# A change to a kernel

A Trainium2 kernel in raw Bass. Each change is traced through the code before it is run; then its result is given, and at the end why.

## The inputs

From the reference program:

~~~python
kernel_name = 'mk_xattn_ffn_d1_seqx_r8_f7d9f7'
~~~

The reference program's inputs, by name, type and shape:

~~~text
x: float32 [4, 256, 256]
ctx_1024: float32 [4, 256, 128]
L0_xattn_in_proj_w: float32 [256, 128]
L0_xattn_conv_w: float32 [256, 4]
L0_xattn_conv_b: float32 [256]
L0_xattn_x_proj_w: float32 [40, 256]
L0_xattn_dt_proj_w: float32 [256, 8]
L0_xattn_dt_proj_b: float32 [256]
L0_xattn_A_log: float32 [256, 16]
L0_xattn_D: float32 [256]
L0_ffn_gate_w: float32 [256, 8]
L0_ffn_w1: float32 [8, 256, 128]
L0_ffn_b1: float32 [8, 128]
L0_ffn_w2: float32 [8, 128, 256]
L0_ffn_b2: float32 [8, 256]
L0_ffn_shared_w1: float32 [256, 256]
L0_ffn_shared_b1: float32 [256]
L0_ffn_shared_w2: float32 [256, 256]
L0_ffn_shared_b2: float32 [256]
~~~

## The kernel

This version passes the check below. Parts that the changes do not touch are left out, as marked.

~~~python
import math
from contextlib import ExitStack
import concourse.bass as bass
from concourse import mybir
F32 = mybir.dt.float32
F32R = mybir.dt.float32r
BF16 = mybir.dt.bfloat16
U32 = mybir.dt.uint32
ALU = mybir.AluOpType
ACT = mybir.ActivationFunctionType
P = 128
LN_EPS = 1e-5
def mamba_xattn_moe_ffn(
    nc: bass.Bass,
    x_in: bass.AP,
    ctx_in: bass.AP,
    in_proj_w: bass.AP,
    conv_w: bass.AP,
    conv_b: bass.AP,
    x_proj_w: bass.AP,
    dt_proj_w: bass.AP,
    dt_proj_b: bass.AP,
# ... lines 23 to 34 left out
):
    B, L, DI = x_in.shape
    DM = ctx_in.shape[2]
    DC = conv_w.shape[1]
    DR = dt_proj_w.shape[1]
    DS = A_log.shape[1]
    NE, D, H = w1.shape
    CH = DI // P
    LT = L // P
    T = B * LT
    PAIRS = B // 2
    BP = B // PAIRS
    W = BP * L
    TP = T // PAIRS
    UNITS = DS * CH
    SUMS = (DS, DS - 2)
    SH = shared_w1.shape[1]
    HC = NE + SH // P
    PAD = DC - 1
    LP = L + PAD + 1
    assert DM == P and D == DI and H == P and W == 512 and CH == 2 and LT == 2
    BC = 2 * DS
    assert BC == 32
    XR = 3 * BC + DR
    with ExitStack() as ctx:
        def sb(name, shape, dt=F32):
            return ctx.enter_context(nc.sbuf_tensor(name, shape, dt))
        def sem(name):
            return ctx.enter_context(nc.semaphore(name))
        NA, NC, ND, NH, NP = 4, 3, 3, 3, 5
        NHID = 4
# ... lines 66 to 80 left out
        xp_nat = sb("xp_nat", [DR + BC, DI])
        xpT = sb("xpT", [P, CH, XR])
        dt_nat = sb("dt_nat", [P, CH, P])
        dtT = sb("dtT", [P, CH, P])
        skip = dt_nat
        ident = sb("ident", [P, P])
        selector = sb("selector", [3 * BC, BC], BF16)
        u = sb("u", [P, PAIRS, CH, W])
        sz = sb("sz", [P, PAIRS, CH, W])
        minus_half = sb("minus_half", [P, T])
        zstat = sb("zstat", [P, T, 6])
        zmv = sb("zmv", [P, T, 2])
        zrstd = sb("zrstd", [P, T])
# ... lines 94 to 112 left out
        xf = ctx_nat[:].rearrange("p (t r) d -> p t (r d)", r=2)
        xfT = sb("xfT", [P, 2, CH, T * P], F32R)
# ... lines 115 to 131 left out
        hc = w_up[:].rearrange("p c j h -> p (c j h)")[:, 0:NP * W].rearrange("p (s w) -> p s w", w=W)
# ... lines 133 to 138 left out
        bank = [ctx.enter_context(nc.psum_tensor(f"bank{i}", [P, 512], F32)) for i in range(8)]
# ... lines 140 to 174 left out
        h_xfT = sem("h_xfT")
        s_hidh = sem("s_hidh")
# ... lines 177 to 185 left out
        s_u = sem("s_u")
# ... lines 187 to 202 left out
        s_delta = sem("s_delta")
# ... lines 204 to 212 left out
        s_hc = sem("s_hc")
        s_y = sem("s_y")
        s_yf = sem("s_yf")
        s_tail = sem("s_tail")
        s_yT = sem("s_yT")
        s_x2 = sem("s_x2")
        s_nst = sem("s_nst")
        s_nmv = sem("s_nmv")
        s_nr = sem("s_nr")
        s_xf = sem("s_xf")
        s_xfT = sem("s_xfT")
        s_xfTe = sem("s_xfTe")
        s_lg = sem("s_lg")
        s_lgT = sem("s_lgT")
        s_lgTe = sem("s_lgTe")
        s_lge = sem("s_lge")
        s_mx = sem("s_mx")
        s_mi = sem("s_mi")
# ... lines 231 to 236 left out
        k_skip = sem("k_skip")
        s_nmr = sem("s_nmr")
        s_up = sem("s_up")
# ... lines 240 to 246 left out
        def as_rows(v):
            return v.rearrange("(c p) -> c p", p=P)
        def chans(v):
            return v.rearrange("(c p) k -> p c k", p=P)
        def batches(ap):
            return ap.rearrange("p (b l) -> p b l", b=BP)
        def conv_out(q, c):
            return p_sum[0][c] if q == 0 else (bank[4], p_m)[c]
        def ctx_out(q):
            return (p_b[0], p_c[1])[q]
        def dt_out(q, c):
            return p_b[c] if q == 0 else (bank[4], p_m)[c]
        def misc(q, g):
            return ((bank[5], bank[6]), (bank[4], bank[7]))[q][g]
        def groups_with(m):
            q, j = divmod(m, HC)
            return q * (NE + 1) + min(j, NE) + 1
        w_blocks = [(w_up[:, c, j:j + 5], w_ups[:, 0, c, j:j + 5], w_ups[:, 1, c, j:j + 5]) for j in (0, 5) for c in range(CH)]
        w_blocks += [(w_dn[:, j:j + 2], w_dns[:, 0, j:j + 2], w_dns[:, 1, j:j + 2]) for j in range(0, HC, 2)]
        UPS = 2 * CH
        def weights_low(engine, queue, k):
            raw, high, low = w_blocks[k]
            queue.wait_ge(h_up if k < UPS else h_dn, k + 1 if k < UPS else k + 1 - UPS)
            engine.tensor_tensor(low, raw, high.bitcast(F32), ALU.subtract).then_inc(e_up if k < UPS else e_dn, 1)
        last_n = hst[:, (PAIRS * DS - 1) % NH]
        assert (PAIRS * DS - 2) * CH % NP + CH <= NP
        def drive_factor(engine, queue, q, c):
            queue.wait_ge(s_delta, q * CH + c + 1)
            engine.tensor_tensor(du[:, q, c, :], delta[:, q, c, :], u[:, q, c, :], ALU.mult).then_inc(s_du, 1)
        block = ctx.enter_context(nc.Block())
        @block.sync
        def _(sp_):
            def load(dst, src, done):
                sp_.dma_start(dst, src).then_inc(done, 16)
            def load_ctx(q):
                load(ctx_nat[:, q * TP:(q + 1) * TP, :], ctx_tok[:, q * TP:(q + 1) * TP, :], l_ctx[q])
# ... lines 283 to 308 left out
        def _(pool):
# ... lines 310 to 316 left out
            for r in range(3):
                nc.gpsimd.affine_select(out=selector[:], in_=selector[:], compare_op=ALU.not_equal, fill=1.0,
                                        base=-BC * r, pattern=[[-1, BC]], channel_multiplier=1).then_inc(k_sel, 1)
                pool.wait_ge(k_sel, r + 1)
            nc.gpsimd.memset(minus_half[:], -0.5).then_inc(k_const, 1)
            nc.gpsimd.iota(experts[:], [[1, NE]], base=0, channel_multiplier=0,
                           allow_small_or_imprecise_dtypes=True).then_inc(k_const, 1)
            nc.gpsimd.memset(gates[:, :, NE:NE + 1], 1.0).then_inc(k_const, 1)
            for slot in decay:
                nc.gpsimd.memset(slot.rearrange("p c (b l) -> p (c b) l", b=BP)[:, :, 0:1], 0.0).then_inc(k_const, 1)
            nc.gpsimd.memset(e_base[:], math.e).then_inc(k_const, 1)
            pool.wait_ge(k_const, 2)
            def rstd(o, var, steps, done):
                nc.gpsimd.tensor_scalar(o, var, LN_EPS, None, ALU.add).then_inc(k_pool, 1)
                pool.wait_ge(k_pool, steps)
                nc.gpsimd.tensor_tensor(o, o, minus_half[:, 0:var.shape[1]], ALU.pow).then_inc(done, 1)
            for q in range(PAIRS):
                pool.wait_ge(s_zmv, (q + 1) * TP)
                rstd(zrstd[:, q * TP:(q + 1) * TP], zmv[:, q * TP:(q + 1) * TP, 1], 3 + q, s_zr)
            pool.wait_ge(s_aneg, 1)
            nc.gpsimd.tensor_scalar(aneg[:], aneg[:], -1.0, None, ALU.mult).then_inc(s_aneg, 1)
            for k in range(UPS):
                weights_low(nc.gpsimd, pool, k)
            pool.wait_ge(e_up, UPS)
            def gate_exp(q):
                pool.wait_ge(s_gd, q + 1)
                pool.wait_ge(k_const, 5 + NA)
                a, b = q * TP, (q + 1) * TP
                nc.gpsimd.tensor_tensor(ge[:, a:b], e_base[:], gd[:, a:b], ALU.pow).then_inc(s_ge, 1)
            def token_rstd(q):
                a, b = q * TP, (q + 1) * TP
                pool.wait_ge(s_nmv, b)
                rstd(nrstd[:, a:b], nmv[:, a:b, 1], 3 + PAIRS + q, s_nr)
            for q in range(PAIRS):
                for n in range(DS):
                    if q == 0 and n == 12:
                        drive_factor(nc.gpsimd, pool, 1, 0)
                    if q == 1 and n == 5:
                        token_rstd(0)
                    k = q * DS + n
                    if k == PAIRS * DS - 1:
                        break
                    for c in range(CH):
                        i = k * CH + c
                        if i == 0:
                            pool.wait_ge(s_first, 1)
                        else:
                            pool.wait_ge(s_h, k + 1)
                        pool.wait_ge(s_cbc, k + 1)
                        if i >= NP:
                            pool.wait_ge(s_y, i - NP + 1)
                        nc.gpsimd.tensor_tensor(hc[:, i % NP, :], hst[:, k % NH, c, :], c_bc[:, k % NC, :], ALU.mult).then_inc(s_hc, 1)
            gate_exp(0)
            for m in range(PAIRS * HC):
                if m == 5:
                    token_rstd(1)
                if m == HC + 1:
                    gate_exp(1)
                pool.wait_ge(s_hid32, m + 1)
                if m >= NHID:
                    pool.wait_ge(s_dn, 2 * groups_with(m - NHID))
                nc.gpsimd.tensor_tensor(hid_low[:, m % NHID, :], hid32[:, m % 2, :], hid_high[:, m % NHID, :].bitcast(F32),
                                        ALU.subtract).then_inc(s_hid, 1)
        @block.scalar
        def _(act):
# ... lines 382 to 385 left out
            act.wait_ge(t_ctx, 1)
            nc.scalar.copy(ctxT[:, 0, 0:BP, PAD:PAD + L], batches(ctx_out(0)[:])).then_inc(h_ctx, 1)
            for c in range(CH):
                act.wait_ge(t_taps, c + 1)
                nc.scalar.copy(w_tapsT[:, 0, c], p_sum[0][c][:].rearrange("p (k d) -> p k d", k=DC)).then_inc(h_taps, 1)
            def silu_u(q, c):
                act.wait_ge(s_xc, q * CH + c + 1)
                act.wait_ge(e_cols, 1)
                nc.scalar.activation(u[:, q, c, :], conv_out(q, c)[:], ACT.Silu, bias=cb[:, c:c + 1]).then_inc(s_u, 1)
            def silu_z(t):
                q = t // TP
                b, c = divmod(t - q * TP, LT)
                nc.scalar.activation(sz[:, q, c, b * L:(b + 1) * L], x[:, t, :], ACT.Silu, scale=zrstd[:, t:t + 1],
                                     bias=znmr[:, t:t + 1]).then_inc(s_sz, 1)
            def dt_rows(q):
                act.wait_ge(s_xd, q + 1)
                if q:
                    act.wait_ge(s_v, q * CH)
                nc.scalar.copy(xdt[3 * BC:XR, :], p_m[3 * BC:XR, :]).then_inc(s_xdt, 1)
            def softplus_abs(q, c):
                act.wait_ge(s_v, q * CH + c + 1)
                if q:
                    act.wait_ge(s_delta, c + 1)
                nc.scalar.activation(sp[:, c, :], dt_out(q, c)[:], ACT.Abs, bias=dtb[:, c:c + 1]).then_inc(s_abs, 1)
            def bc_high(q):
                nc.scalar.copy(bc3[:, q, :], p_m[0:3 * BC, :]).then_inc(s_hi, 1)
            def bc_middle(q):
                act.wait_ge(s_rest, q + 1)
                nc.scalar.copy(bc3[0:2 * BC, q, :], bc_rest[:]).then_inc(s_mid, 1)
            def positive(q, c):
                act.wait_ge(s_v, q * CH + c + 1)
                act.wait_ge(s_delta, c + 1)
                nc.scalar.activation(vpos[:, c, :], dt_out(q, c)[:], ACT.Relu, bias=dtb[:, c:c + 1]).then_inc(s_vpos, 1)
            def norm_scale(q):
                a = q * TP
                act.wait_ge(s_nmr, 1)
                for t in range(TP):
                    nc.scalar.activation(xf[:, t, :], x[:, a + t, :], ACT.Identity, scale=nrstd[:, a + t:a + t + 1],
                                         bias=nnmr[:, t:t + 1]).then_inc(s_xf, 1)
            def logits_out(q):
                act.wait_ge(s_lgT, q + 1)
                if q:
                    act.wait_ge(s_lg, q)
                nc.scalar.copy(lgT, misc(q, 1)[0:NE, :]).then_inc(s_lgTe, 1)
            def gatesT_out(q):
                act.wait_ge(s_gT, q + 1)
                act.wait_ge(s_tail, 2)
                nc.scalar.copy(gatesT[:, q * W:(q + 1) * W], misc(1, q)[0:NE + 1, :]).then_inc(s_gTe, 1)
            def softplus_exp(q, c):
                act.wait_ge(s_abs, q * CH + c + 1)
                nc.scalar.activation(sp[:, c, :], sp[:, c, :], ACT.Exp, scale=-1.0).then_inc(s_ex, 1)
            def softplus_log(q, c):
                act.wait_ge(s_ex, q * CH + c + 1)
                nc.scalar.activation(sp[:, c, :], sp[:, c, :], ACT.Ln, bias=1.0).then_inc(s_ln, 1)
            def weights_high(k):
                raw, high, low = w_blocks[k]
                act.wait_ge(l_dn, 32)
                nc.scalar.copy(high, raw).then_inc(h_dn, 1)
            def spread_C(q, n):
                k = q * DS + n
                act.wait_ge(s_C, k + 1)
                if k >= NC:
                    act.wait_ge(s_hc, (k - NC + 1) * CH)
                nc.scalar.copy(c_bc[:, k % NC, :], p_c[k % 2][:]).then_inc(s_cbc, 1)
            def xfT_out(q, c):
                act.wait_ge(s_xfT, q * CH + c + 1)
                nc.scalar.copy(xfT[:, 0, c, q * W:(q + 1) * W], misc(q, c)[:]).then_inc(h_xfT, 1)
            silu_u(0, 0)
            silu_u(0, 1)
            act.wait_ge(s_z, 1)
            for t in range(TP):
# ... lines 457 to 471 left out
            for q in range(PAIRS):
                for n in range(DS):
                    for c in range(CH):
                        k = q * DS + n
                        if n == 0:
                            act.wait_ge(s_delta, q * CH + c + 1)
                        if k >= NA:
                            act.wait_ge(s_h, k - NA + 1)
# ... lines 480 to 500 left out
                    if q == 1 and n in (1, 2, 3, 4, 5):
                        weights_high(UPS + n - 1)
                    if q == 1 and n == 9:
                        norm_scale(0)
                    if q == 1 and n in (12, 13):
                        xfT_out(0, n - 12)
            logits_out(0)
            nc.scalar.preload_act_table_set("silu_and_others")
            act.wait_ge(s_h, PAIRS * DS - NA + 1)
            for t in range(TP, T):
                silu_z(t)
            nc.scalar.preload_act_table_set("gelu_and_others")
            act.wait_ge(s_delta, PAIRS * CH)
            for q in range(PAIRS):
                for j in range(HC):
                    m = q * HC + j
                    act.wait_ge(s_up, m + 1)
                    if m >= NHID:
                        act.wait_ge(s_dn, 2 * groups_with(m - NHID))
                    nc.scalar.activation(hid_high[:, m % NHID, :], p_up[m % 3][:], ACT.Gelu, bias=b1T[:, j:j + 1]).then_inc(s_hidh, 1)
                    if m >= 2:
                        act.wait_ge(s_hid, m - 1)
                    nc.scalar.activation(hid32[:, m % 2, :], p_up[m % 3][:], ACT.Gelu, bias=b1T[:, j:j + 1]).then_inc(s_hid32, 1)
                    if q == 0 and j in (6, 7):
                        xfT_out(1, j - 6)
                    if (q, j) == (0, 9):
                        logits_out(1)
                    if (q, j) in ((0, 4), (1, 3)):
                        gatesT_out(q)
        @block.vector
        def _(dve):
            nc.vector.memset(dt_nat[:], 0.0).then_inc(k_zero, 1)
            dve.wait_ge(l_win, 32)
            for c in range(CH):
                for k in range(DC):
                    nc.vector.tensor_scalar(w_taps[:, c, k, :], w_in[:, c, :], cw[:, c, k:k + 1], None, ALU.mult).then_inc(s_taps, 1)
            def ctx_low(q):
                dve.wait_ge(h_ctx, q + 1)
                ours = slice(q * BP, (q + 1) * BP)
                nc.vector.tensor_tensor(ctxT[:, 1, ours, PAD:PAD + L], batches(ctx_out(q)[:]),
                                        ctxT[:, 0, ours, PAD:PAD + L].bitcast(F32), ALU.subtract).then_inc(e_ctx, 1)
            ctx_low(0)
            for c in range(CH):
                dve.wait_ge(h_taps, c + 1)
                nc.vector.tensor_tensor(w_tapsT[:, 1, c], p_sum[0][c][:].rearrange("p (k d) -> p k d", k=DC),
                                        w_tapsT[:, 0, c].bitcast(F32), ALU.subtract).then_inc(e_taps, 1)
            dve.wait_ge(t_xp, 1)
            xpt = p_c[0][:, 0:CH * (DR + BC)].rearrange("p (c r) -> p c r", c=CH)
# ... lines 549 to 554 left out
            def norm_z(q):
                a, b = q * TP, (q + 1) * TP
                dve.wait_ge(l_x[q], 16)
                for t in range(a, b):
                    nc.vector.bn_stats(zstat[:, t, :], x[:, t, :]).then_inc(s_zst, 1)
                for t in range(a, b):
                    dve.wait_ge(s_zst, t + 1)
                    nc.vector.bn_aggr(zmv[:, t, :], zstat[:, t, :]).then_inc(s_zmv, 1)
            def norm_z_offset(q):
                a, b = q * TP, (q + 1) * TP
                dve.wait_ge(s_zr, q + 1)
                nc.vector.scalar_tensor_tensor(znmr[:, a:b], zmv[:, a:b, 0], -1.0, zrstd[:, a:b], ALU.mult,
                                               ALU.mult).then_inc(s_z, 1)
            def bc_rests(q):
                dve.wait_ge(s_hi, q + 1)
                if q:
                    dve.wait_ge(s_bc3, q)
                nc.vector.tensor_tensor(bc_rest[:], p_m[0:2 * BC, :], bc3[0:2 * BC, q, :], ALU.subtract).then_inc(s_rest, 1)
            def bc_low(q):
                dve.wait_ge(s_mid, q + 1)
                third = bc3[BC:2 * BC, q, :]
                nc.vector.tensor_tensor(third, bc_rest[BC:2 * BC, :], third, ALU.subtract).then_inc(s_bc3, 1)
            def positive(q, c):
                dve.wait_ge(s_abs, q * CH + c + 1)
                nc.vector.tensor_scalar(vpos[:, c, :], dt_out(q, c)[:], dtb[:, c:c + 1], 0.0, ALU.add, ALU.max).then_inc(s_vpos, 1)
            def softplus_end(q, c):
                dve.wait_ge(s_ln, q * CH + c + 1)
                dve.wait_ge(s_vpos, q * CH + c + 1)
                nc.vector.tensor_tensor(delta[:, q, c, :], vpos[:, c, :], sp[:, c, :], ALU.add).then_inc(s_delta, 1)
            def drive(k):
                q, n = divmod(k, DS)
                if n == 0:
                    dve.wait_ge(s_du, (q + 1) * CH)
                dve.wait_ge(s_B, k + 1)
                if k >= ND:
                    dve.wait_ge(s_h, k - ND + 1)
                nc.vector.tensor_tensor(dbu[:, k % ND], du[:, q], p_b[n % 2][:].unsqueeze(1).to_broadcast([P, CH, W]),
                                        ALU.mult).then_inc(s_dbu, 1)
            def scan(k):
                dve.wait_ge(s_dbu, k + 1)
                dve.wait_ge(s_decay, (k + 1) * CH)
                if k >= NH:
                    dve.wait_ge(s_hc, (k - NH + 1) * CH)
                nc.vector.tensor_tensor_scan(*(slot.rearrange("p c w -> p (c w)") for slot in (
                    hst[:, k % NH], decay[k % NA], dbu[:, k % ND])), 0.0, ALU.mult, ALU.add).then_inc(s_h, 1)
            def drive_first(c):
                dve.wait_ge(s_du, c + 1)
                dve.wait_ge(s_B, 1)
                nc.vector.tensor_tensor(dbu[:, 0, c], du[:, 0, c], p_b[0][:], ALU.mult).then_inc((s_drive1, s_dbu)[c], 1)
            def scan_first(c):
                dve.wait_ge((s_drive1, s_dbu)[c], 1)
                dve.wait_ge(s_decay, c + 1)
                nc.vector.tensor_tensor_scan(hst[:, 0, c], decay[0][:, c], dbu[:, 0, c], 0.0, ALU.mult,
                                             ALU.add).then_inc((s_first, s_h)[c], 1)
            def finish_y(q):
                dve.wait_ge(s_y, sum(SUMS[:q + 1]) * CH)
                dve.wait_ge(s_sz, (q + 1) * TP)
                if q:
                    dve.wait_ge(s_yT, q * TP)
                for c in range(CH):
                    if q:
                        dve.wait_ge(s_tail, 2)
                        nc.vector.tensor_tensor(yt[:, c, :], p_sum[q][c][:], last_n[:, c, :], ALU.add).then_inc(s_tail, 1)
                        dve.wait_ge(s_tail, 3 + c)
                    nc.vector.tensor_tensor(yt[:, c, :], yt[:, c, :] if q else p_sum[q][c][:], sz[:, q, c, :],
                                            ALU.mult).then_inc(s_yf, 1)
            def last_product():
                n_last = PAIRS * DS - 1
                dve.wait_ge(s_cbc, n_last + 1)
                dve.wait_ge(s_h, n_last + 1)
                nc.vector.tensor_tensor(last_n, last_n, c_bc[:, n_last % NC, :].unsqueeze(1).to_broadcast([P, CH, W]),
                                        ALU.mult).then_inc(s_tail, 1)
            def last_sum():
                i = (PAIRS * DS - 2) * CH
                dve.wait_ge(s_hc, i + CH)
                dve.wait_ge(s_tail, 1)
                nc.vector.tensor_tensor(last_n, last_n, hc[:, i % NP:i % NP + CH, :], ALU.add).then_inc(s_tail, 1)
            def residual(q, g):
                t = q * TP + 2 * g
                dve.wait_ge(s_yT, t + 2)
                nc.vector.tensor_tensor(x[:, t:t + 2, :], x[:, t:t + 2, :], misc(q, g)[:].rearrange("p (t d) -> p t d", t=2),
                                        ALU.add).then_inc(s_x2, 1)
            def norm(q):
                a, b = q * TP, (q + 1) * TP
                dve.wait_ge(s_x2, b // 2)
                for t in range(a, b):
                    nc.vector.bn_stats(nstat[:, t, :], x[:, t, :]).then_inc(s_nst, 1)
                for t in range(a, b):
                    dve.wait_ge(s_nst, t + 1)
                    nc.vector.bn_aggr(nmv[:, t, :], nstat[:, t, :]).then_inc(s_nmv, 1)
            def norm_offset(q):
                a, b = q * TP, (q + 1) * TP
                dve.wait_ge(s_nr, q + 1)
                nc.vector.scalar_tensor_tensor(nnmr[:], nmv[:, a:b, 0], -1.0, nrstd[:, a:b], ALU.mult,
                                               ALU.mult).then_inc(s_nmr, 1)
            def norm_scale(q):
                a, b = q * TP, (q + 1) * TP
                dve.wait_ge(s_nr, q + 1)
                for t in range(a, b):
                    nc.vector.tensor_scalar(xf[:, t - a, :], x[:, t, :], nmv[:, t, 0:1], nrstd[:, t:t + 1], ALU.subtract,
                                            ALU.mult).then_inc(s_xf, 1)
            def xfT_low(q, c):
                dve.wait_ge(h_xfT, q * CH + c + 1)
                ours = slice(q * W, (q + 1) * W)
                nc.vector.tensor_tensor(xfT[:, 1, c, ours], misc(q, c)[:], xfT[:, 0, c, ours].bitcast(F32),
                                        ALU.subtract).then_inc(s_xfTe, 1)
            def top2(q):
                a, b = q * TP, (q + 1) * TP
                dve.wait_ge(s_lg, q + 1)
                nc.vector.tensor_copy(lg[:, a:b, :], misc(q, 1)[:, 0:TP * NE].rearrange("p (t e) -> p t e", t=TP)).then_inc(s_lge, 1)
                dve.wait_ge(s_lge, q + 1)
                for t in range(a, b):
                    nc.vector.max(mx[:, t, :], lg[:, t, :]).then_inc(s_mx, 1)
                for t in range(a, b):
                    dve.wait_ge(s_mx, t + 1)
                    nc.vector.max_index(mi[:, t, :], mx[:, t, :], lg[:, t, :]).then_inc(s_mi, 1)
                nc.vector.tensor_tensor(gd[:, a:b], mx[:, a:b, 1], mx[:, a:b, 0], ALU.subtract).then_inc(s_gd, 1)
                dve.wait_ge(s_mi, b)
                nc.vector.tensor_copy(mif[:, a:b, :], mi[:, a:b, 0:2]).then_inc(s_g, 1)
            def gate(q):
                a, b = q * TP, (q + 1) * TP
                g = 8 * q
                dve.wait_ge(s_ge, q + 1)
                nc.vector.tensor_scalar(gs[:, a:b], ge[:, a:b], 1.0, None, ALU.add).then_inc(s_g, 1)
                dve.wait_ge(s_g, g + 2)
                nc.vector.reciprocal(g12[:, a:b, 0], gs[:, a:b]).then_inc(s_g, 1)
                dve.wait_ge(s_g, g + 3)
                nc.vector.tensor_tensor(g12[:, a:b, 1], ge[:, a:b], g12[:, a:b, 0], ALU.mult).then_inc(s_g, 1)
                dve.wait_ge(k_const, 4)
                for r in range(2):
                    nc.vector.tensor_tensor(hot[:, a:b, r, :], experts[:].unsqueeze(1).to_broadcast([P, TP, NE]),
                                            mif[:, a:b, r:r + 1].to_broadcast([P, TP, NE]), ALU.is_equal).then_inc(s_g, 1)
                    dve.wait_ge(s_g, g + 5 + r)
                for r in range(2):
                    nc.vector.tensor_tensor(hot[:, a:b, r, :], hot[:, a:b, r, :],
                                            g12[:, a:b, r:r + 1].to_broadcast([P, TP, NE]), ALU.mult).then_inc(s_g, 1)
                dve.wait_ge(s_g, g + 8)
                nc.vector.tensor_tensor(gates[:, a:b, 0:NE], hot[:, a:b, 0, :], hot[:, a:b, 1, :], ALU.add).then_inc(s_gates, 1)
            norm_z(0)
            dve.wait_ge(e_cols, 1)
            for c in range(CH):
                nc.vector.tensor_scalar(skip[:, c], ident[:], dsk[:, c:c + 1], None, ALU.mult).then_inc(k_skip, 1)
            norm_z_offset(0)
            dve.wait_ge(l_gw, 16)
            nc.vector.tensor_copy(gws[:, 0], gw[:]).then_inc(h_gw, 1)
            dve.wait_ge(h_gw, 1)
            nc.vector.tensor_tensor(gws[:, 1], gw[:], gws[:, 0].bitcast(F32), ALU.subtract).then_inc(e_gw, 1)
            dve.wait_ge(t_ctx, 2)
            nc.vector.tensor_copy(ctxT[:, 0, BP:B, PAD:PAD + L], batches(ctx_out(1)[:])).then_inc(h_ctx, 1)
# ... lines 704 to 722 left out
            for q in range(PAIRS):
                for n in range(DS):
# ... lines 725 to 731 left out
                    if q == 0:
                        if n == 7:
                            bc_rests(1)
                        if n == 13:
                            bc_low(1)
                        if n in (10, 12):
                            softplus_end(1, n // 2 - 5)
                        if n == 14:
                            drive_factor(nc.vector, dve, 1, 1)
                    if q == 1:
                        if n == 2:
                            finish_y(0)
                        if n == 3:
                            residual(0, 0)
                            residual(0, 1)
                        if n == 4:
                            norm(0)
                        if n == 6:
                            norm_offset(0)
                        if n in (12, 13):
                            xfT_low(0, n - 12)
            last_product()
            weights_low(nc.vector, dve, UPS)
            top2(0)
            last_sum()
            weights_low(nc.vector, dve, UPS + 1)
            finish_y(1)
            gate(0)
            for q in range(PAIRS):
                dve.wait_ge(s_gates, q + 1)
                for j in range(NE + 1):
                    if q == 0 and j in (0, 4, 5):
                        weights_low(nc.vector, dve, UPS + 2 + max(j - 3, 0))
                    for t in range(TP):
                        m = (q * (NE + 1) + j) * 2 + t // 2
                        dve.wait_ge(s_dn, m + 1)
                        tile = q * TP + t
                        done = (q * (NE + 1) + j) * TP + t
                        if j:
                            dve.wait_ge(s_acc, done - TP + 1)
                        po = p_o[m % 3][:, (t % 2) * D:(t % 2 + 1) * D]
                        if j < NE:
                            nc.vector.scalar_tensor_tensor(x[:, tile, :], po, gates[:, tile, j:j + 1], x[:, tile, :],
                                                           ALU.mult, ALU.add).then_inc(s_acc, 1)
                        else:
                            nc.vector.tensor_tensor(x[:, tile, :], x[:, tile, :], po, ALU.add).then_inc(s_acc, 1)
                    if q == 0:
                        if j == 1:
                            residual(1, 0)
                            residual(1, 1)
                        if j == 2:
                            norm(1)
                        if j == 3:
                            norm_scale(1)
                        if j in (5, 6):
                            xfT_low(1, j - 5)
                        if j == 7:
                            top2(1)
                        if j == NE:
                            gate(1)
        @block.tensor
        def _(pe):
            def transpose(o, i):
                n = i.shape[0]
                return nc.tensor.transpose(o, i, ident[0:n, 0:n])
            def split_matmul(o, left, right, start=True, stop=True):
                nc.tensor.matmul(o, left[0], right[0], start=start, stop=False)
                nc.tensor.matmul(o, left[0], right[1], start=False, stop=False)
                return nc.tensor.matmul(o, left[1], right[0], start=False, stop=stop)
            def transpose_ctx(q):
                pe.wait_ge(l_ctx[q], 16)
                for t in range(TP):
                    last = transpose(ctx_out(q)[:, t * P:(t + 1) * P], ctx_nat[:, q * TP + t, :])
                last.then_inc(t_ctx, 1)
            pe.wait_ge(k_ident, 1)
            for _ in range(6):
                last = nc.tensor.matmul(p_m[:, 0:P], ident[:], ident[:], start=True, stop=True)
            last.then_inc(k_warm, 1)
            transpose_ctx(0)
            for c in range(CH):
                for k in range(DC):
                    pe.wait_ge(s_taps, c * DC + k + 1)
                    last = transpose(p_sum[0][c][:, k * P:(k + 1) * P], w_taps[:, c, k, :])
                last.then_inc(t_taps, 1)
            pe.wait_ge(l_xp, 16)
            for c in range(CH):
                last = transpose(p_c[0][:, c * (DR + BC):(c + 1) * (DR + BC)], xp_nat[:, c * P:(c + 1) * P])
            last.then_inc(t_xp, 1)
            pe.wait_ge(l_dt, 16)
            pe.wait_ge(l_vec, 80)
# ... lines 822 to 825 left out
            def convolve(q, c):
                pe.wait_ge(e_ctx, q + 1)
                pe.wait_ge(e_taps, c + 1)
                if q == 1 and c == 1:
                    pe.wait_ge(s_rest, 1)
                    pe.wait_ge(s_xdt, 1)
                ours = slice(q * BP, (q + 1) * BP)
                for k in range(DC):
                    last = split_matmul(conv_out(q, c)[:], [w_tapsT[:, r, c, k, :] for r in range(2)],
                                        [ctxT[:, r, ours, k:k + L] for r in range(2)], start=(k == 0), stop=(k == DC - 1))
                last.then_inc(s_xc, 1)
            def project(q):
                pe.wait_ge(s_u, (q + 1) * CH)
                if q == 0:
                    pe.wait_ge(e_xp, 4)
                    pe.wait_ge(e_cols, 1)
                for c in range(CH):
                    last = nc.tensor.matmul(p_m[0:XR, :], xpT[:, c, :], u[:, q, c, :], start=(c == 0), stop=(c == CH - 1))
                last.then_inc(s_xd, 1)
            def dt_project(q, c):
                pe.wait_ge(s_xdt, q + 1)
                if q == 1 and c == 1:
                    pe.wait_ge(s_rest, q + 1)
                nc.tensor.matmul(dt_out(q, c)[:], dtT[3 * BC:XR, c, :], xdt[3 * BC:XR, :], start=True,
                                 stop=True).then_inc(s_v, 1)
            def spread(k):
                q, n = divmod(k, DS)
                if n == 0:
                    pe.wait_ge(s_bc3, q + 1)
                    pe.wait_ge(k_sel, 3)
                if k < 2:
                    pe.wait_ge(s_vpos, k + 1)
                else:
                    pe.wait_ge(s_dbu, k - 1)
                nc.tensor.matmul(p_b[n % 2][:], selector[:, n:n + 1].to_broadcast([3 * BC, P]), bc3[:, q, :], start=True,
                                 stop=True).then_inc(s_B, 1)
                if k >= 2:
                    pe.wait_ge(s_cbc, k - 1)
                elif k == 0:
                    pe.wait_ge(e_xp, 4)
                else:
                    pe.wait_ge(e_ctx, 2)
                nc.tensor.matmul(p_c[k % 2][:], selector[:, DS + n:DS + n + 1].to_broadcast([3 * BC, P]), bc3[:, q, :],
                                 start=True, stop=True).then_inc(s_C, 1)
            def start_sum(q):
                pe.wait_ge(k_skip, CH)
                for c in range(CH):
                    if q:
                        pe.wait_ge(s_abs, q * CH + c + 1)
                    nc.tensor.matmul(p_sum[q][c][:], skip[:, c], u[:, q, c, :], start=True, stop=False)
            def sum_n(i):
                q, n, c = i // UNITS, i % UNITS // CH, i % CH
                pe.wait_ge(s_hc, i + 1)
                nc.tensor.matmul(p_sum[q][c][:], ident[:], hc[:, i % NP, :], start=False,
                                 stop=(n == SUMS[q] - 1)).then_inc(s_y, 1)
            def transpose_y(q, g):
                pe.wait_ge(s_yf, (q + 1) * CH)
                for h in range(2):
                    for c in range(CH):
                        last = transpose(misc(q, g)[:, h * D + c * P:h * D + (c + 1) * P],
                                         yt[:, c, (2 * g + h) * P:(2 * g + h + 1) * P])
                    last.then_inc(s_yT, 1)
            def transpose_xf(q, c):
                pe.wait_ge(s_xf, (q + 1) * TP)
                for t in range(TP):
                    last = transpose(misc(q, c)[:, t * P:(t + 1) * P], xf[:, t, c * P:(c + 1) * P])
                last.then_inc(s_xfT, 1)
            def logits(q):
                pe.wait_ge(s_xfTe, (q + 1) * CH)
                pe.wait_ge(e_gw, 1)
                for c in range(CH):
                    last = split_matmul(misc(q, 1)[0:NE, :], [gws[:, r, c, :] for r in range(2)],
                                        [xfT[:, r, c, q * W:(q + 1) * W] for r in range(2)], start=(c == 0),
                                        stop=(c == CH - 1))
                last.then_inc(s_lgT, 1)
            def transpose_logits(q):
                pe.wait_ge(s_lgTe, q + 1)
                for t in range(TP):
                    last = transpose(misc(q, 1)[:, t * NE:(t + 1) * NE], lgT[:, t * P:(t + 1) * P])
                last.then_inc(s_lg, 1)
            def transpose_gates(q):
                pe.wait_ge(s_gates, q + 1)
                pe.wait_ge(*((s_lge, PAIRS) if q else (s_x2, TP // 2 + 1)))
                for t in range(TP):
                    last = transpose(misc(1, q)[0:NE + 1, t * P:(t + 1) * P], gates[:, q * TP + t, :])
                last.then_inc(s_gT, 1)
            def up(q, j):
                m = q * HC + j
                if m == 0:
                    pe.wait_ge(e_up, UPS)
                if j == 0:
                    pe.wait_ge(s_xfTe, (q + 1) * CH)
                if m >= 3:
                    pe.wait_ge(s_hid32, m - 2)
                elif m == 0:
                    pe.wait_ge(s_xfTe, CH)
                else:
                    pe.wait_ge(s_dbu, PAIRS * DS - 2 + m)
                for c in range(CH):
                    last = split_matmul(p_up[m % 3][:], [w_ups[:, r, c, j, :] for r in range(2)],
                                        [xfT[:, r, c, q * W:(q + 1) * W] for r in range(2)], start=(c == 0),
                                        stop=(c == CH - 1))
                last.then_inc(s_up, 1)
            convolve(0, 0)
            convolve(0, 1)
# ... lines 931 to 937 left out
            spread(1)
            start_sum(0)
            for k in range(PAIRS * DS + 1):
                if k + 2 < PAIRS * DS:
                    spread(k + 2)
                if k == PAIRS * DS - 1:
                    transpose_logits(0)
                if 0 <= k - PAIRS * DS + 1 < 2:
                    up(0, k - PAIRS * DS + 2)
                if 2 <= k < PAIRS * DS:
                    for c in range(CH):
                        sum_n((k - 2) * CH + c)
                q, n = divmod(k, DS)
                if q == 0:
                    if n == 4:
                        project(1)
# ... lines 954 to 957 left out
                if q == 1:
                    if n == 2:
                        transpose_y(0, 0)
                        transpose_y(0, 1)
                    if n == 9:
                        transpose_xf(0, 0)
                        transpose_xf(0, 1)
                    if n == 13:
                        logits(0)
                    if n == 14:
                        up(0, 0)
            def down(q, j):
                if q == 0 and j == 0:
                    pe.wait_ge(s_cbc, PAIRS * DS)
                if q == 0 and j == 1:
                    pe.wait_ge(s_lge, 1)
                if q == 0:
                    pe.wait_ge(e_dn, min(j // 2 + 1, HC // 2))
                chunks = [j] if j < NE else list(range(NE, HC))
                if j == NE:
                    pe.wait_ge(l_b2, 32)
                    pe.wait_ge(s_gTe, q + 1)
                banks = [(q * (NE + 1) + j) * 2 + g for g in range(2)]
                for jj in chunks:
                    pe.wait_ge(s_hid, q * HC + jj + 1)
                    for m, g in zip(banks, range(2)):
                        if m >= 3 and jj == chunks[0]:
                            pe.wait_ge(s_acc, 2 * (m - 2))
                        for h in range(2):
                            t = 2 * g + h
                            po = p_o[m % 3][:, h * D:(h + 1) * D]
                            if jj == NE:
                                nc.tensor.matmul(po, gatesT[:, (q * TP + t) * P:(q * TP + t + 1) * P], b2a[:],
                                                 start=(h == 0), stop=False)
                            slot = (q * HC + jj) % NHID
                            last = split_matmul(po, [part[:, slot, t * P:(t + 1) * P] for part in (hid_high, hid_low)],
                                                [w_dns[:, r, jj, :] for r in range(2)], start=(j < NE),
                                                stop=(j < NE or (jj == chunks[-1] and h == 1)))
                        if jj == chunks[-1]:
                            last.then_inc(s_dn, 1)
            for q in range(PAIRS):
                for j in range(NE):
# ... lines 1000 to 1002 left out
                    if q == 0:
# ... lines 1004 to 1006 left out
                        if j == 2:
                            transpose_gates(0)
                        if j == 4:
                            pe.wait_ge(s_gTe, 1)
                            transpose_xf(1, 0)
                            transpose_xf(1, 1)
                        if j == 7:
                            logits(1)
                            up(1, 0)
                            transpose_logits(1)
                            up(1, 1)
                    if q == 1 and j == 0:
                        transpose_gates(1)
                down(q, NE)
_INS = ['x', 'ctx_1024', 'L0_xattn_in_proj_w', 'L0_xattn_conv_w', 'L0_xattn_conv_b', 'L0_xattn_x_proj_w',
# ... lines 1022 to 1024 left out
_OUTS = [((4, 256, 256), 'float32')]
def kernel(**inputs):
# ... lines 1027 to 1032 left out
    for name in _INS:
        a = _np.ascontiguousarray(inputs[name])
        arrays[f"in_{name}_dram"] = a
        args.append(nc.dram_tensor(f"in_{name}_dram", a.shape, _mybir.dt.from_np(a.dtype), kind="ExternalInput").ap())
    for i, (shape, dtype) in enumerate(_OUTS):
        dt = _mybir.dt.from_np(_np.dtype(dtype))
        args.append(nc.dram_tensor(f"out_{i}_dram", shape, dt, kind="ExternalOutput").ap())
# ... lines 1040 to 1044 left out
~~~

## The check

Each version is built for the chip and then run in the instruction-level simulator with its race detector on. The run must end, and the outputs must be finite and agree with the reference within bounds. A version can fail by a data race, a semaphore race, a deadlock, NaN or inf, wrong values, a read of memory that it has not written, or a refusal by the build. The simulator fills memory that was never written with NaN and refuses most reads of bytes that still belong to an earlier tile.

## Change 1, to the kernel above

~~~diff
--- before.py
+++ after.py
@@ -47,7 +47,7 @@
     W = BP * L
     TP = T // PAIRS
     UNITS = DS * CH
-    SUMS = (DS, DS - 2)
+    SUMS = (DS, DS - 3)
     SH = shared_w1.shape[1]
     HC = NE + SH // P
     PAD = DC - 1
@@ -84,6 +84,7 @@
         dtT = sb("dtT", [P, CH, P])
         skip = dt_nat
         ident = sb("ident", [P, P])
+        minus_ident = sb("minus_ident", [P, P], F32R)
         selector = sb("selector", [3 * BC, BC], BF16)
         u = sb("u", [P, PAIRS, CH, W])
         sz = sb("sz", [P, PAIRS, CH, W])
@@ -221,6 +222,7 @@
         s_nr = sem("s_nr")
         s_xf = sem("s_xf")
         s_xfT = sem("s_xfT")
+        s_xfl = sem("s_xfl")
         s_xfTe = sem("s_xfTe")
         s_lg = sem("s_lg")
         s_lgT = sem("s_lgT")
@@ -269,7 +271,7 @@
             queue.wait_ge(h_up if k < UPS else h_dn, k + 1 if k < UPS else k + 1 - UPS)
             engine.tensor_tensor(low, raw, high.bitcast(F32), ALU.subtract).then_inc(e_up if k < UPS else e_dn, 1)
         last_n = hst[:, (PAIRS * DS - 1) % NH]
-        assert (PAIRS * DS - 2) * CH % NP + CH <= NP
+        assert (PAIRS * DS - 2) * CH % NP + CH <= NP and (PAIRS * DS - 3) * CH % NP + CH <= NP
         def drive_factor(engine, queue, q, c):
             queue.wait_ge(s_delta, q * CH + c + 1)
             engine.tensor_tensor(du[:, q, c, :], delta[:, q, c, :], u[:, q, c, :], ALU.mult).then_inc(s_du, 1)
@@ -349,8 +351,8 @@
                 rstd(nrstd[:, a:b], nmv[:, a:b, 1], 3 + PAIRS + q, s_nr)
             for q in range(PAIRS):
                 for n in range(DS):
-                    if q == 0 and n == 12:
-                        drive_factor(nc.gpsimd, pool, 1, 0)
+                    if q == 0 and n in (12, 13):
+                        drive_factor(nc.gpsimd, pool, 1, n - 12)
                     if q == 1 and n == 5:
                         token_rstd(0)
                     k = q * DS + n
@@ -366,8 +368,11 @@
                         if i >= NP:
                             pool.wait_ge(s_y, i - NP + 1)
                         nc.gpsimd.tensor_tensor(hc[:, i % NP, :], hst[:, k % NH, c, :], c_bc[:, k % NC, :], ALU.mult).then_inc(s_hc, 1)
+            weights_low(nc.gpsimd, pool, UPS)
             gate_exp(0)
             for m in range(PAIRS * HC):
+                if m in (2, 4, 6, 8):
+                    weights_low(nc.gpsimd, pool, UPS + m // 2)
                 if m == 5:
                     token_rstd(1)
                 if m == HC + 1:
@@ -447,6 +452,9 @@
                 if k >= NC:
                     act.wait_ge(s_hc, (k - NC + 1) * CH)
                 nc.scalar.copy(c_bc[:, k % NC, :], p_c[k % 2][:]).then_inc(s_cbc, 1)
+            def xfT_low(q, c):
+                act.wait_ge(s_xfl, q * CH + c + 1)
+                nc.scalar.copy(xfT[:, 1, c, q * W:(q + 1) * W], misc(q, c)[:]).then_inc(s_xfTe, 1)
             def xfT_out(q, c):
                 act.wait_ge(s_xfT, q * CH + c + 1)
                 nc.scalar.copy(xfT[:, 0, c, q * W:(q + 1) * W], misc(q, c)[:]).then_inc(h_xfT, 1)
@@ -504,13 +512,15 @@
                         norm_scale(0)
                     if q == 1 and n in (12, 13):
                         xfT_out(0, n - 12)
+                    if q == 1 and n in (14, 15):
+                        xfT_low(0, n - 14)
             logits_out(0)
             nc.scalar.preload_act_table_set("silu_and_others")
             act.wait_ge(s_h, PAIRS * DS - NA + 1)
+            act.wait_ge(s_delta, PAIRS * CH)
             for t in range(TP, T):
                 silu_z(t)
             nc.scalar.preload_act_table_set("gelu_and_others")
-            act.wait_ge(s_delta, PAIRS * CH)
             for q in range(PAIRS):
                 for j in range(HC):
                     m = q * HC + j
@@ -523,6 +533,8 @@
                     nc.scalar.activation(hid32[:, m % 2, :], p_up[m % 3][:], ACT.Gelu, bias=b1T[:, j:j + 1]).then_inc(s_hid32, 1)
                     if q == 0 and j in (6, 7):
                         xfT_out(1, j - 6)
+                    if q == 0 and j in (7, 8):
+                        xfT_low(1, j - 7)
                     if (q, j) == (0, 9):
                         logits_out(1)
                     if (q, j) in ((0, 4), (1, 3)):
@@ -613,9 +625,9 @@
                     dve.wait_ge(s_yT, q * TP)
                 for c in range(CH):
                     if q:
-                        dve.wait_ge(s_tail, 2)
+                        dve.wait_ge(s_tail, 3)
                         nc.vector.tensor_tensor(yt[:, c, :], p_sum[q][c][:], last_n[:, c, :], ALU.add).then_inc(s_tail, 1)
-                        dve.wait_ge(s_tail, 3 + c)
+                        dve.wait_ge(s_tail, 4 + c)
                     nc.vector.tensor_tensor(yt[:, c, :], yt[:, c, :] if q else p_sum[q][c][:], sz[:, q, c, :],
                                             ALU.mult).then_inc(s_yf, 1)
             def last_product():
@@ -624,11 +636,12 @@
                 dve.wait_ge(s_h, n_last + 1)
                 nc.vector.tensor_tensor(last_n, last_n, c_bc[:, n_last % NC, :].unsqueeze(1).to_broadcast([P, CH, W]),
                                         ALU.mult).then_inc(s_tail, 1)
-            def last_sum():
-                i = (PAIRS * DS - 2) * CH
-                dve.wait_ge(s_hc, i + CH)
-                dve.wait_ge(s_tail, 1)
-                nc.vector.tensor_tensor(last_n, last_n, hc[:, i % NP:i % NP + CH, :], ALU.add).then_inc(s_tail, 1)
+            def last_sums():
+                for step, k in enumerate((PAIRS * DS - 3, PAIRS * DS - 2)):
+                    i = k * CH
+                    dve.wait_ge(s_hc, i + CH)
+                    dve.wait_ge(s_tail, 1 + step)
+                    nc.vector.tensor_tensor(last_n, last_n, hc[:, i % NP:i % NP + CH, :], ALU.add).then_inc(s_tail, 1)
             def residual(q, g):
                 t = q * TP + 2 * g
                 dve.wait_ge(s_yT, t + 2)
@@ -653,11 +666,6 @@
                 for t in range(a, b):
                     nc.vector.tensor_scalar(xf[:, t - a, :], x[:, t, :], nmv[:, t, 0:1], nrstd[:, t:t + 1], ALU.subtract,
                                             ALU.mult).then_inc(s_xf, 1)
-            def xfT_low(q, c):
-                dve.wait_ge(h_xfT, q * CH + c + 1)
-                ours = slice(q * W, (q + 1) * W)
-                nc.vector.tensor_tensor(xfT[:, 1, c, ours], misc(q, c)[:], xfT[:, 0, c, ours].bitcast(F32),
-                                        ALU.subtract).then_inc(s_xfTe, 1)
             def top2(q):
                 a, b = q * TP, (q + 1) * TP
                 dve.wait_ge(s_lg, q + 1)
@@ -691,6 +699,7 @@
                 dve.wait_ge(s_g, g + 8)
                 nc.vector.tensor_tensor(gates[:, a:b, 0:NE], hot[:, a:b, 0, :], hot[:, a:b, 1, :], ALU.add).then_inc(s_gates, 1)
             norm_z(0)
+            nc.vector.tensor_scalar(minus_ident[:], ident[:], -1.0, None, ALU.mult).then_inc(k_skip, 1)
             dve.wait_ge(e_cols, 1)
             for c in range(CH):
                 nc.vector.tensor_scalar(skip[:, c], ident[:], dsk[:, c:c + 1], None, ALU.mult).then_inc(k_skip, 1)
@@ -736,8 +745,6 @@
                             bc_low(1)
                         if n in (10, 12):
                             softplus_end(1, n // 2 - 5)
-                        if n == 14:
-                            drive_factor(nc.vector, dve, 1, 1)
                     if q == 1:
                         if n == 2:
                             finish_y(0)
@@ -748,20 +755,14 @@
                             norm(0)
                         if n == 6:
                             norm_offset(0)
-                        if n in (12, 13):
-                            xfT_low(0, n - 12)
             last_product()
-            weights_low(nc.vector, dve, UPS)
             top2(0)
-            last_sum()
-            weights_low(nc.vector, dve, UPS + 1)
+            last_sums()
             finish_y(1)
             gate(0)
             for q in range(PAIRS):
                 dve.wait_ge(s_gates, q + 1)
                 for j in range(NE + 1):
-                    if q == 0 and j in (0, 4, 5):
-                        weights_low(nc.vector, dve, UPS + 2 + max(j - 3, 0))
                     for t in range(TP):
                         m = (q * (NE + 1) + j) * 2 + t // 2
                         dve.wait_ge(s_dn, m + 1)
@@ -783,8 +784,6 @@
                             norm(1)
                         if j == 3:
                             norm_scale(1)
-                        if j in (5, 6):
-                            xfT_low(1, j - 5)
                         if j == 7:
                             top2(1)
                         if j == NE:
@@ -835,11 +834,13 @@
                                         [ctxT[:, r, ours, k:k + L] for r in range(2)], start=(k == 0), stop=(k == DC - 1))
                 last.then_inc(s_xc, 1)
             def project(q):
-                pe.wait_ge(s_u, (q + 1) * CH)
                 if q == 0:
                     pe.wait_ge(e_xp, 4)
                     pe.wait_ge(e_cols, 1)
+                else:
+                    pe.wait_ge(s_u, PAIRS * CH)
                 for c in range(CH):
+                    pe.wait_ge(s_u, q * CH + c + 1)
                     last = nc.tensor.matmul(p_m[0:XR, :], xpT[:, c, :], u[:, q, c, :], start=(c == 0), stop=(c == CH - 1))
                 last.then_inc(s_xd, 1)
             def dt_project(q, c):
@@ -868,7 +869,7 @@
                 nc.tensor.matmul(p_c[k % 2][:], selector[:, DS + n:DS + n + 1].to_broadcast([3 * BC, P]), bc3[:, q, :],
                                  start=True, stop=True).then_inc(s_C, 1)
             def start_sum(q):
-                pe.wait_ge(k_skip, CH)
+                pe.wait_ge(k_skip, 1 + CH)
                 for c in range(CH):
                     if q:
                         pe.wait_ge(s_abs, q * CH + c + 1)
@@ -888,8 +889,13 @@
             def transpose_xf(q, c):
                 pe.wait_ge(s_xf, (q + 1) * TP)
                 for t in range(TP):
-                    last = transpose(misc(q, c)[:, t * P:(t + 1) * P], xf[:, t, c * P:(c + 1) * P])
+                    last = nc.tensor.matmul(misc(q, c)[:, t * P:(t + 1) * P], xf[:, t, c * P:(c + 1) * P], ident[:],
+                                            is_transpose=True, start=(t == 0), stop=(t == TP - 1))
                 last.then_inc(s_xfT, 1)
+            def subtract_high(q, c):
+                pe.wait_ge(h_xfT, q * CH + c + 1)
+                nc.tensor.matmul(misc(q, c)[:], minus_ident[:], xfT[:, 0, c, q * W:(q + 1) * W], start=False,
+                                 stop=True, skip_group_check=True).then_inc(s_xfl, 1)
             def logits(q):
                 pe.wait_ge(s_xfTe, (q + 1) * CH)
                 pe.wait_ge(e_gw, 1)
@@ -944,7 +950,7 @@
                     transpose_logits(0)
                 if 0 <= k - PAIRS * DS + 1 < 2:
                     up(0, k - PAIRS * DS + 2)
-                if 2 <= k < PAIRS * DS:
+                if 2 <= k < PAIRS * DS - 1:
                     for c in range(CH):
                         sum_n((k - 2) * CH + c)
                 q, n = divmod(k, DS)
@@ -962,9 +968,11 @@
                     if n == 9:
                         transpose_xf(0, 0)
                         transpose_xf(0, 1)
-                    if n == 13:
+                    if n in (11, 12):
+                        subtract_high(0, n - 11)
+                    if n == 14:
                         logits(0)
-                    if n == 14:
+                    if n == 15:
                         up(0, 0)
             def down(q, j):
                 if q == 0 and j == 0:
@@ -1010,6 +1018,8 @@
                             pe.wait_ge(s_gTe, 1)
                             transpose_xf(1, 0)
                             transpose_xf(1, 1)
+                        if j in (5, 6):
+                            subtract_high(1, j - 5)
                         if j == 7:
                             logits(1)
                             up(1, 0)
~~~

### Trace

1. The diff, in order.
- `SUMS` second entry 14→13, for pair 1.
- `minus_ident` [P, P] F32R (512 bytes per partition) and semaphore `s_xfl` are new.
- The `hc` assertion gains a second term.
- Pool: `drive_factor(1, 1)` at n=13, all five `w_dn` low blocks (`e_dn`).
- ScalarE: `xfT_low` copies `misc(q, c)` into `xfT[:, 1]` after `s_xfl`; the `s_delta` wait moves above `silu_z`.
- VectorE: `last_sums` replaces `last_sum`, `s_tail` thresholds rise; `xfT_low`, one `drive_factor` and the `weights_low` calls leave; `minus_ident` is written with `k_skip`.
- TensorE: `project` waits per c; `start_sum` waits `1 + CH`; `transpose_xf` sets start flags; `subtract_high` is new; `sum_n` stops one trip earlier; in the k loop `logits(0)` moves n=13→14 and `up(0, 0)` n=14→15.

2. Does the shorter sum still cover every term? `sum_n` runs for k=2..30, i=0..57. Pair 1's last is i=57, n=12, so `stop` falls at `SUMS[1] - 1` = 12. `finish_y(1)` waits for `s_y` 29·2 = 58, exactly reached. Terms 29 and 30 sit in `hc` i=58..61, slots 3, 4, 0, 1, and Pool's last need is `s_y` 57 for i=61. `last_sums` takes slots 3:5 and then 0:2, both within NP=5. Term 31 is `last_product`. All terms are present.

3. The `s_tail` ladder: product gives 1, the sums wait for 1 and 2 and give 2 and 3. `finish_y` waits for 3, adds (4), waits for 4; then adds (5), waits for 5. Could `gatesT_out`, still at `act.wait_ge(s_tail, 2)`, run before the second sum's read? Its other wait, `s_gT`, follows `s_gates`, which VectorE produces only after waiting in its own queue for tail 5. The stale 2 is therefore covered by a longer chain.

4. Pool's `e_dn`: blocks at the end of the `hc` loop and before m=2, 4, 6, 8 give counts 1..5. `down(0, j)` needs min(j//2+1, 5): 1 at j=0, 2 at j=2, 3 at j=4, 4 at j=6, 5 at j=8. Each block precedes the `hid_low` that the same `down` needs through `s_hid`, and `h_dn` comes from ScalarE at n=1..5. Supply matches demand. Whether the `w_dns` storage overlaps something is in the lines left out.

5. `minus_ident` reads `ident` before `e_cols`. Who ordered that? VectorE has already run `ctx_low(0)`, which waits for `h_ctx`; ScalarE raised that after `t_ctx`, and TensorE raised that after `k_ident`. `start_sum` waits for `k_skip` 3, so TensorE sees the matrix before `subtract_high`.

6. Does `subtract_high` really accumulate? In `transpose_xf` only t=0 clears the bank's bits, and t=1..3 write other columns whose bits are clear, so they overwrite and set. The Trainium skill's PSUM page says that an fp32 transpose sets the bits on its outputs, and that a matmul without `first_mm` adds where a bit is set. ScalarE's read in between leaves the bits alone. The result is xf^T minus its high part. It waits for `h_xfT`, so the read of that bank has finished.

7. Waits near n=11..15. TensorE k=27 waits for `h_xfT` 1, which ScalarE gives at its n=12. ScalarE's decay there needs `s_h` 25. Its spread of C(28) needs `s_C` 29, already available from `spread(29)` at k=27. k=28 waits for `h_xfT` 2, from n=13. k=30 runs `logits(0)`, waiting for `s_xfTe` 2, from ScalarE n=15; that needs `s_xfl` 2, raised at k=28. No cycle shows in the printed waits; the exact place of `spread_C` is in the part left out. For pair 1, `subtract_high(1, 0)` at j=5 needs `xfT_out(1, 0)` after gelu 6, and `xfT_low(1, 0)` follows gelu 7; the placement of the `up` calls there is left out too.

8. Now the moved `up(0, 0)`. The body of the k loop is, in order: `spread`, `transpose_logits(0)` at k=31, `if 0 <= k - PAIRS * DS + 1 < 2: up(0, k - PAIRS * DS + 2)`, `sum_n`, and then `q, n = divmod(k, DS)` with the n hunks. With PAIRS·DS = 32:
- k=30: (q, n) = (1, 14): `logits(0)`. No `up`.
- k=31: 31-32+1 = 0, so `up(0, 1)` is issued first. At the bottom (q, n) = (1, 15), so `up(0, 0)` follows.
- k=32: 1, so `up(0, 2)`; here q = 2 and nothing else matches.
The order on TensorE is now `up(0, 1)`, `up(0, 0)`, `up(0, 2)`. Under the former placement at n=14, `up(0, 0)` was issued at k=30, ahead of both.

9. What does the consumer count? Every `up` ends `last.then_inc(s_up, 1)`. ScalarE, m=0: `act.wait_ge(s_up, m + 1)`, that is 1, and then Gelu reads `p_up[0]`. The first increment is that of `up(0, 1)`, which wrote `p_up[1]`. So the wait for 1 passes while the six matmuls of `up(0, 0)` into `p_up[0]` are still ahead. For m=1 the wait is 2, met after both, so that one is safe; m=2 waits for 3 and is safe as well.

10. Does anything else hold ScalarE's m=0 Gelu behind `up(0, 0)`? Its earlier waits are `s_lgT` (from `logits(0)` at k=30), `s_h` 29, `s_delta` 4 and `s_up` 1. None comes from an instruction after `up(0, 0)`. The m≥NHID and m≥2 waits do not apply. In the other direction, `up(0, 0)` waits for `e_up` and `s_xfTe` only, not for ScalarE's m=0. Table loads and the `silu_z` calls may delay ScalarE in time, but that is not an ordering edge. The PSUM page also counts a TensorE write against a ScalarE read of one bank and quadrant as a collision.

11. Does `up(0, 1)` running first break anything itself? It lacks the `e_up` and `s_xfTe` waits of m=0, but `logits(0)` already waited for `s_xfTe` 2, and Pool's `hc` products, whose `s_hc` TensorE has waited for, follow Pool's own `e_up` wait. Its operands are therefore ordered; the fault is only in the count.

12. Weighing. The `s_up` count is wrong on every schedule: the semaphore no longer proves that `p_up[0]` is written when Gelu 0 reads it. If timing lets ScalarE through early, the values are wrong too, but the unordered write and read is a fact of the program. The wait is met by the increments of one in-order engine, so it is not a semaphore race in itself. The arithmetic and the other handshakes close as far as printed. The forecast is a data race between `up(0, 0)` writing `p_up[0]` and the first Gelu reading it.

Verdict before the run: it fails with a data race (chance of passing: 4 in 100).

### Result

The version failed with a data race.

~~~text
PsumBankConflict: PSUM bank conflict (core 0): Activation READ(bank5) and the earlier PE WRITE(bank5) both use PSUM bank 5, partitions 0-31, and nothing orders them: the earlier instruction is PE instruction #249 and engine Activation is only synchronized with PE instructions through #243.
Prior Instruction I-2007 :  PE Matmult out=[dt.float32@bank5_set:[[512, 128], [1, 512]]] in=[dt.float32r@xfT_set+1024:[[4096, 128], [1, 512]], dt.float32r@w_ups_set+3840:[[5120, 128], [1, 128]]] start_tensor_calc=False stop_tensor_calc=True tile_size=(128, 128) tile_position=(0, 0)  update:S[s_up]++1
Current Instruction I-798 : ACT Activation wait:S[s_up]>=1 out=[dt.float32r@ctxT_set:[[2080, 128], [1, 512]]] in=[dt.float32@bank5_set:[[512, 128], [1, 512]], dt.float32@cols_set+6:[[16, 128], [1, 1]], 1, 0] func=ActivationFunctionType.Gelu  update:S[s_hidh]++1
~~~

## Trying a fix

Steps 8 to 10 found this. PE #249 on bank 5 is the last matmul of `up(0, 0)`; I-798 is Gelu m=0, released by `up(0, 1)`'s increment. The repair issues `up(0, 0)` first: n == 14, behind `logits(0)`, restores that order.

~~~diff
--- before.py
+++ after.py
@@ -973,5 +973,5 @@
                     if n == 14:
                         logits(0)
-                    if n == 15:
+                    if n == 14:
                         up(0, 0)
             def down(q, j):
~~~

At k=30 `up(0, 0)` follows `logits(0)`, which has already waited for `s_xfTe` 2, so bank 5's last copy is done and no new wait delays the loop. The `s_up` counts 1, 2, 3 then match `p_up[0]`, `p_up[1]`, `p_up[2]`. No counter or space total changes. The remaining risk is a fault this one hid, such as storage shared by `w_dns` in the left-out lines; that weighs less than the closed order. Chance of passing: 87 in 100.

The patched version passed the check.

The run confirms the order on the simulator, the patched version not having been run on a chip. The patch cures the fault: `s_up` 1 again follows the writes to `p_up[0]`. It gives up one line of the change, the trip between `logits(0)` and `up(0, 0)`; the rest stays. A call at k = 31 ahead of the `up(0, 1)` line would also give the order. The try named storage shared by `w_dns` only as a possible risk, since the lines that would show it are left out.

## Why change 1 failed

The rule comes from the code: a wait for a count on a shared semaphore covers a tile only if the count cannot be reached before that tile's producer has finished. Before the change, issuing `up(0, 0)` at k = 30 gave the wait for 1 that meaning. A chip is exposed too: the Gelu can read an unfinished sum, and the PSUM page says that such a collision raises an error and returns wrong data. Whether timing overlaps them was not run.

The trace in hindsight. The forecast was right, by the right cause. Step 8 decided it by running the loop at k = 30, 31 and 32; steps 9 and 10 carried it to the Gelu. One false detail stands in step 7: "`s_C` 29, already available from `spread(29)` at k=27". `spread(k)` raises `s_C` to k + 1, so `spread(28)` at k = 26 gives 29 and `spread(29)` gives 30; the absence of a cycle there is unaffected. Steps 4 and 7 left points to lines not printed: storage overlap, the place of `spread_C`, and the later `up` calls. The patched version keeps those parts and passed, which settles them for the simulator only.

To carry over. When a producer call moves within a loop whose body issues sibling calls on the same semaphore, run the last trips in body order and check that each count still stands for the bank its consumer reads.
